# A change to a kernel

A Trainium2 kernel in raw Bass. Each change is traced through the code before it is run; then its result is given, and at the end why.

## The inputs

From the reference program:

~~~python
kernel_name = 'mk_gnn_resnorm_d4_gnn_r8_1c951b'
~~~

The reference program's inputs, by name, type and shape:

~~~text
x: float32 [12500, 32]
src: int32 [400000]
dst: int32 [400000]
edge_attr_3: float32 [400000, 3]
edge_weight: float32 [400000]
L0_gnn_W: float32 [32, 32]
L0_gnn_b: float32 [32]
L1_gnn_w: float32 [4, 32, 32]
L1_gnn_fc_w: float32 [1, 64]
L1_gnn_fc_b: float32 [1]
L1_gnn_bias: float32 [32]
L3_gnn_w1: float32 [1, 64]
L3_gnn_b1: float32 [64]
L3_gnn_w2: float32 [64, 384]
L3_gnn_b2: float32 [384]
~~~

## The kernel

This version passes the check below. Parts that the changes do not touch are left out, as marked.

~~~python
from contextlib import ExitStack, contextmanager
from math import pi, sqrt
import concourse.bass as bass
from concourse import mybir
F32 = mybir.dt.float32
I32 = mybir.dt.int32
U16 = mybir.dt.uint16
BF16 = mybir.dt.bfloat16
F16 = mybir.dt.float16
ALU = mybir.AluOpType
ACT = mybir.ActivationFunctionType
AX = mybir.AxisListType
P = 128
NODES = 12500
EDGES = 400000
F = 32
HEADS = 4
HIDDEN = 64
RADIAL = 384
BINS = -(-NODES // P)
LAST = NODES - (BINS - 1) * P
COLS = EDGES // P
PER = 4
GROUP = P * PER
SLOTS = 4
# ... lines 26 to 32 stand in the diff
TCOLS = TABLE // P
LISTED = {n: P * -(-(TURNS[n] * SLOTS * PIECES[n]) // P) for n in PIECES}
BY_DST = 8
FAR = 40
SRC_AT = F + 1 + HEADS
DST_AT = SRC_AT + 1
TRASH = EDGES + GROUP
BIG = 1e30
QUARTER = P // 4
EPS = 1e-5
BATCH = 7
LOT = 14
QUAD = P // F
MUL = 8
RANGE = 50.0
# ... lines 48 to 53 stand in the diff
STRIP = 16
STRIPS_A_TURN = 4
STRIPS = STRIPS_A_TURN * -(-(EDGES // P + BLOCKS * BINS - 1 + BLOCKS * (STRIP - 1)) // (STRIP * STRIPS_A_TURN))
STRIP_TURNS = STRIPS // STRIPS_A_TURN
LOT_TILES = STRIP // 2
TILE_COLS = STRIP * -(-STRIPS // P)
TILES = P * TILE_COLS
PARTS = 3
# ... lines 62 to 64 left out
    def sem(name):
        made.append(nc.alloc_semaphore(name))
        return made[-1]
    k.sem = sem
# ... lines 69 to 76 left out
class Steps:
    def __init__(self, engine, semaphore):
        self.engine, self.semaphore, self.n = engine, semaphore, 0
    def restart(self):
        self.engine.sem_clear(self.semaphore)
        self.n = 0
    def step(self, instruction):
        instruction.then_inc(self.semaphore, 1)
        self.n += 1
        return self.n
    def wait(self, n=None):
        self.engine.wait_ge(self.semaphore, self.n if n is None else n)
def spread(ap, axis, n):
    ap = ap.unsqueeze(axis)
    shape = list(ap.shape)
    shape[axis] = n
    return ap.broadcast_to(shape)
def windows(tile, first, dims):
    whole = tile[:]
    return bass.AP(whole.tensor, whole.offset + first, [list(whole.ap[0])] + [list(d) for d in dims])
def loop(engine, first, end):
    return engine.bass.Fori(first, end, engines=[engine.engine], head_slot={engine.engine: 0})
def turn(i, slot, of):
    return i * (SLOTS // of) + slot // of + 1
# ... lines 101 to 108 left out
def setup(nc, k):
    with stage(nc, k) as ctx:
# ... lines 111 to 117 left out
        def _(pool):
# ... lines 119 to 122 left out
            pool.memset(k.ident[:], 0.0).then_inc(cleared, 1)
            pool.memset(k.before[:], 1.0).then_inc(cleared, 1)
# ... lines 125 to 162 left out
def pack_edges(nc, k, q):
# ... lines 164 to 167 left out
    with stage(nc, k) as ctx:
# ... lines 169 to 176 left out
        sums = ctx.enter_context(nc.psum_tensor("dst_sums", [P, 2, 512], F32))
# ... lines 178 to 196 left out
        def _(sp):
# ... lines 198 to 203 left out
            def store_rows(c):
                sp.wait_ge(chunk_packed, c + 1)
                cut = slice(c * CHUNK, (c + 1) * CHUNK)
                sp.dma_start(k.edges_by_dst[0:EDGES, :].rearrange("(p t) w -> p t w", p=P)[:, cut, :],
                             k.rows[:, cut, :]).then_inc(rows_stored, 16)
# ... lines 209 to 217 left out
            sp.dma_start(k.edges_by_dst[EDGES:EDGES + GROUP, :].rearrange("(p j) w -> p j w", p=P),
                         tail[:, :, 0:BY_DST]).then_inc(tail_stored, 16)
# ... lines 220 to 302 left out
    def sb(n, shape, dt=F32):
        return ctx.enter_context(nc.sbuf_tensor(f"{name}_{n}", shape, dt))
    q = Memory()
    q.bins, q.mine = sb("bins", [P, COLS], BF16), sb("mine", [P, COLS], U16)
    q.signs = sb("signs", [P, BINS + 1])
    q.count, q.total, q.start, q.first = (sb(n, [P, BINS]) for n in ("count", "total", "start", "first"))
    q.pieces, q.last_piece, q.shift = (sb(n, [P, BINS]) for n in ("pieces", "last_piece", "shift"))
    q.pieces_i = sb("pieces_i", [P, BINS], I32)
    q.passed = sb("passed", [P, TCOLS, BINS - 1])
    q.bin_of, q.start_of, q.node_of = (sb(n, [P, TCOLS]) for n in ("bin_of", "start_of", "node_of"))
    q.entry = sb("entry_made", [P, 3, TCOLS], I32)
# ... lines 314 to 320 left out
def count_bins(act, k, q, steps, first=0, end=BINS + 1):
# ... lines 322 to 326 left out
def find_counts(dve, s, q, signed=BINS + 1):
    s.step(dve.tensor_scalar(q.signs[:, 0:signed], q.signs[:, 0:signed], float(COLS), 0.5, ALU.add, ALU.mult))
    s.wait()
    s.step(dve.tensor_tensor(q.count[:], q.signs[:, 0:BINS], q.signs[:, 1:BINS + 1], ALU.subtract))
    s.wait()
def sum_counts(pe, k, q, sums, summed):
    pe.matmul(sums[:, 0, 0:BINS], k.ones[:], q.count[:], start=True, stop=True)
    pe.matmul(sums[:, 1, 0:BINS], k.before[:], q.count[:], start=True, stop=True).then_inc(summed, 1)
def make_table(dve, s, k, q, sums, name):
    piece = GROUP // PIECES[name]
    one = k.ones[:, 0:1].broadcast_to([P, BINS])
    s.step(dve.tensor_copy(q.total[:], sums[:, 0, 0:BINS]))
    s.wait()
    s.step(dve.tensor_tensor_scan(q.start[:], one, q.total[:], 0.0, ALU.mult, ALU.add))
    s.wait()
    s.step(dve.tensor_tensor(q.start[:], q.start[:], q.total[:], ALU.subtract))
    s.wait()
    s.step(dve.scalar_tensor_tensor(q.first[:], q.start[:], -1.0, sums[:, 1, 0:BINS], ALU.add, ALU.add))
    s.step(dve.tensor_scalar(q.pieces_i[:], q.total[:], float(piece - 1), None, ALU.add))
    s.wait()
# ... lines 347 to 353 stand in the diff
    s.step(dve.tensor_tensor(q.shift[:], q.last_piece[:], q.pieces[:], ALU.subtract))
    s.wait()
    s.step(dve.scalar_tensor_tensor(q.shift[:], q.shift[:], -float(piece), q.start[:], ALU.mult, ALU.add))
    s.wait()
    s.step(dve.tensor_tensor(q.pieces[:, 0:BINS - 1], q.shift[:, 1:BINS], q.shift[:, 0:BINS - 1],
                             ALU.subtract))
    s.step(dve.tensor_tensor(q.passed[:], spread(q.last_piece[:, 0:BINS - 1], 1, TCOLS),
                             spread(k.piece_no[:], 2, BINS - 1), ALU.is_le))
# ... lines 362 to 364 left out
    s.step(dve.tensor_tensor(q.passed[:], q.passed[:], spread(q.pieces[:, 0:BINS - 1], 1, TCOLS), ALU.mult))
# ... lines 366 to 368 left out
    s.step(dve.scalar_tensor_tensor(q.start_of[:], k.piece_no[:], float(piece), q.start_of[:],
                                    ALU.mult, ALU.add))
    s.wait()
    s.step(dve.tensor_scalar(q.entry[:, 0, :], q.start_of[:], float(EDGES), None, ALU.min))
    s.step(dve.tensor_copy(q.entry[:, 1, :], q.bin_of[:]))
# ... lines 374 to 383 left out
def store_table(queue, k, q, name, made, stored):
    queue.wait_ge(made, 1)
    queue.dma_start(k.entry_dram[name].rearrange("e (p c) -> p e c", p=P), q.entry[:]).then_inc(stored, 16)
    queue.dma_start(k.node_dram[name].rearrange("(p c) -> p c", p=P), q.node_of[:]).then_inc(stored, 16)
    queue.wait_ge(stored, 32)
def load_table(queue, k, name, loaded):
    for n, row in enumerate(k.entry[name]):
        queue.dma_start(row, k.entry_dram[name][n:n + 1, 0:LISTED[name]]).then_inc(loaded, 16)
    queue.dma_start(k.first_node[name][:], k.node_dram[name][0:LISTED[name]].partition_broadcast(P)).then_inc(loaded, 16)
    queue.wait_ge(loaded, 16 * len(k.entry[name]) + 16)
# ... lines 394 to 420 left out
def scatter_memory(nc, k, ctx, width, name):
    m = Memory()
    m.index = [ctx.enter_context(nc.sbuf_tensor(f"{name}_index{s}", [P, HALF[s]], I32)) for s in range(2)]
    m.row = [ctx.enter_context(nc.sbuf_tensor(f"{name}_row{s}", [P, HALF[s], width], F32)) for s in range(2)]
# ... lines 425 to 427 left out
def stage_rows(sp, k, m, rows):
    def fetch(i, s):
        at = i * RUN + AT[s]
        sp.dma_start(m.index[s][:], k.place_i[:, bass.ds(at, HALF[s])]).then_inc(m.staged[s], 16)
        sp.dma_start(m.row[s][:], rows[:, bass.ds(at, HALF[s]), :]).then_inc(m.staged[s], 16)
# ... lines 433 to 449 left out
def order_by_dst(nc, k, q):
    with stage(nc, k) as ctx:
# ... lines 452 to 454 left out
        own, places_ready, copied, written = (k.sem(f"dst_{n}") for n in (
# ... lines 456 to 460 left out
        def _(sp):
            with sp.If(in_order(sp)):
                sp.nop()
            with sp.Else():
# ... lines 465 to 467 left out
                sp.dma_start(k.src_dram.rearrange("(p t) -> p t", p=P),
                             k.edges_by_dst[0:EDGES, 0].bitcast(I32).rearrange("(p t) -> p t", p=P),
                             allow_slow_non_contiguous=True).then_inc(copied, 16)
                sp.wait_ge(copied, 16)
# ... lines 472 to 505 left out
def values(nc, engine, row, first, n, most):
    return nc.values_load_multi_w_load_instructions(
        row[:, bass.ds(first, n)], engines=[engine], min_val=0, max_val=most,
        skip_runtime_bounds_check_because="the table is made within these bounds")[1]
# ... lines 510 to 512 left out
    at = values(nc, mybir.EngineType.SP, k.entry["by_dst"][0], (i * SLOTS + s) * HALVES, HALVES, EDGES)
# ... lines 514 to 516 left out
def bins_of(nc, engine, k, name, first, n):
    return values(nc, engine, k.entry[name][1], first, n, BINS - 1)
DEEP = 8
RING = 16
GROUPS = TURNS["by_dst"] * SLOTS
# ... lines 522 to 542 left out
def weighted_sum(nc, k, table, q):
    width = F + 1
    with stage(nc, k) as ctx:
        def sb(n, shape, count):
            return [ctx.enter_context(nc.sbuf_tensor(f"weighted_{n}{s}", shape, F32)) for s in range(count)]
        def sem(n, count):
            return [k.sem(f"weighted_{n}{s}") for s in range(count)]
        def nth(i, s):
            return i * (RING // DEEP) + s // DEEP
        rows = sb("rows", [P, PER, BY_DST], RING)
        far = sb("far", [P, PER, F], RING)
        hot = sb("hot", [P, PER, P], DEEP)
        message = sb("message", [P, PER, width], DEEP)
# ... lines 556 to 558 left out
        extra = ctx.enter_context(nc.psum_tensor("weighted_extra", [P, 512], F32))
        iota = extra[:, 0:P]
        sums = extra[:, P:3 * P].rearrange("p (c n) -> p c n", c=2)
        rows_in, gathered = (sem(n, RING) for n in ("rows_in", "gathered"))
        hot_ready, message_ready, added = (sem(n, DEEP) for n in ("hot_ready", "message_ready", "added"))
# ... lines 564 to 574 left out
        copied = k.sem("weighted_copied")
# ... lines 576 to 578 left out
        entry, first_node = k.entry["by_dst"], k.first_node["by_dst"]
# ... lines 580 to 584 left out
        def _(sp):
# ... lines 586 to 594 left out
            def one_turn(i, again, n=RING):
                for s in range(n):
                    if s % SLOTS == 0:
                        at = numbers(nc, mybir.EngineType.SP, entry[0], i, s, EDGES)
                    if again:
                        sp.wait_ge(added[s % DEEP], nth(i - 1, s) + 1)
# ... lines 601 to 607 left out
            sp.dma_start(k.place_dram[0:EDGES].rearrange("(p t) -> p t", p=P), q.place[:]).then_inc(places_saved, 16)
# ... lines 609 to 612 left out
        def _(pool):
            def one_turn(i, again, n=RING):
                pool.sem_clear(begun)
                for s in range(n):
                    pool.wait_ge(rows_in[s], (i + 1) * (16 * HALVES))
# ... lines 618 to 625 left out
        def _(dve):
# ... lines 627 to 630 left out
            for s in range(DEEP):
                dve.memset(message[s][:, :, F:width], 1.0).then_inc(ones_set, 1)
# ... lines 633 to 637 left out
            def select(i, s, again):
# ... lines 639 to 641 left out
                dve.wait_ge(rows_in[s], (i + 1) * (16 * HALVES))
# ... lines 643 to 646 left out
                if again or s >= DEEP:
                    dve.wait_ge(added[b], nth(i, s))
# ... lines 649 to 683 left out
            dve.tensor_copy(k.sums[:, 0:full * width].rearrange("p (b n) -> p b n", n=PER_BANK * width),
                            total[:, 0:BINS // PER_BANK, 0:PER_BANK * width]).then_inc(copied, 1)
            dve.tensor_copy(k.sums[:, full * width:],
                            total[:, BINS // PER_BANK, 0:(BINS - full) * width]).then_inc(copied, 1)
            dve.wait_ge(copied, 2)
        @block.tensor
        def _(pe):
            pe.wait_ge(zeroed, 1)
            open_sums(pe, total, zeros)
            def one_turn(i, n=RING):
                for s in range(n):
# ... lines 695 to 698 left out
                    pe.wait_ge(message_ready[b], nth(i, s) + 1)
# ... lines 700 to 756 left out
def cut_tiles(nc, k):
    BATCH_COLS, LOOKED = 6, 2 * BINS + 1
    BATCHES = TILE_COLS // BATCH_COLS
    with stage(nc, k) as ctx:
        def sb(n, shape, dt=F32):
            return ctx.enter_context(nc.sbuf_tensor(f"cut_{n}", shape, dt))
        by_block = sb("by_block", [BINS, BLOCKS])
        cell = sb("cell", [BLOCKS, BINS])
        total, ends, start, last, crossed, upto = (
            sb(n, [BLOCKS, BINS]) for n in ("total", "ends", "start", "last", "crossed", "upto"))
# ... lines 767 to 776 left out
        turned, before, summed, based = (
            ctx.enter_context(nc.psum_tensor(f"cut_{n}", [P, 512], F32)) for n in ("turned", "before", "summed", "based"))
        found = [ctx.enter_context(nc.psum_tensor(f"cut_found{c}", [P, BATCH_COLS // 2, 512], F32)) for c in range(1)]
        own, numbered, gathered, in_rows, in_columns, added, rounded, placed, marked, looked_up, taken, stored = (
# ... lines 781 to 912 left out
def fill_tiles(nc, k, listed):
# ... lines 914 to 916 left out
    with stage(nc, k) as ctx:
# ... lines 918 to 920 left out
        turned = [ctx.enter_context(nc.psum_tensor(f"tile_turned{c}", [P, CHUNK, P], F32)) for c in range(2)]
        gathered, local, source_ready, destination_ready, in_psum, copied, listed_in, stored = (
# ... lines 923 to 983 left out
def hop_sum(nc, k, number):
    LOTS = 2 * STRIPS_A_TURN
    HOTS, TURNED, ROWS, SUMS = 2, 4, 2, 4
    BANK_TILES = LOT_TILES // 2
    with nc.sbuf_tensor(f"hop_{number}_sums", [PARTS * F, BLOCKS * WIDE], F32) as sums:
        with stage(nc, k) as ctx:
            def sb(n, shape, dt, count):
                return [ctx.enter_context(nc.sbuf_tensor(f"hop_{number}_{n}{q}", shape, dt)) for q in range(count)]
            def sem(n, count):
                return [k.sem(f"hop_{number}_{n}{q}") for q in range(count)]
# ... lines 994 to 997 left out
            hot = [hots[:, q] for q in range(HOTS)]
# ... lines 999 to 1051 left out
            def _(dve):
                steps = Steps(dve, own)
                part = [parts[:, :, n * F:(n + 1) * F] for n in range(PARTS)]
# ... lines 1055 to 1090 left out
                def added(i, s):
# ... lines 1092 to 1123 left out
            def _(pe):
# ... lines 1125 to 1146 left out
                def bins(i, s, half):
# ... lines 1148 to 1185 left out
        with stage(nc, k) as ctx:
# ... lines 1187 to 1191 left out
            def _(dve):
# ... lines 1193 to 1198 left out
                rows = k.hop_rows[:].rearrange("p b f -> p (b f)")
# ... lines 1200 to 1208 left out
def push_rows(nc, k):
    with stage(nc, k) as ctx:
        def sb(n, shape, count, dt=F32):
            return [ctx.enter_context(nc.sbuf_tensor(f"push_{n}{s}", shape, dt)) for s in range(count)]
        def sem(n, count):
            return [k.sem(f"push_{n}{s}") for s in range(count)]
# ... lines 1215 to 1240 left out
        entry = k.entry["by_dst"]
# ... lines 1242 to 1385 left out
def project_parts(nc, k, ctx, name, memory, source, depth, weights, width, finish):
    BATCHES = BINS // BATCH
    def sem(n):
        return k.sem(f"{name}_{n}")
    staged = [ctx.enter_context(nc.sbuf_tensor(f"{name}_staged{c}", [P, BATCH, depth], F32)) for c in range(2)]
    turned = [ctx.enter_context(nc.sbuf_tensor(f"{name}_turned{c}", [depth, BATCH, P], F32)) for c in range(2)]
    turned_ps, out = memory
    rows_staged, rows_turned, copied, multiplied = sem("rows_staged"), sem("rows_turned"), sem("copied"), sem("multiplied")
# ... lines 1394 to 1431 left out
def project_quads(nc, k, ctx, name, memory, rows, weights, width, finish, stage_rows=None):
    LOTS = BINS // LOT
    def sem(n):
        return k.sem(f"{name}_{n}")
    turned = [ctx.enter_context(nc.sbuf_tensor(f"{name}_turned{c}", [P, 512], F32)) for c in range(2)]
    turned_ps, out = memory
    rows_ready, rows_turned, copied, multiplied, finished = (
        sem(n) for n in ("rows_ready", "rows_turned", "copied", "multiplied", "finished"))
# ... lines 1440 to 1472 left out
    def scalar(act):
        for n in range(LOTS):
            act.wait_ge(rows_turned, n + 1)
            whole, _, bins = quads[-1]
# ... lines 1477 to 1493 left out
def normalize_parts(nc, k, ctx, name, before=None, after=None):
# ... lines 1495 to 1528 left out
def normalize(nc, k, name, before=None, after=None, store=()):
# ... lines 1530 to 1548 left out
def first_update_parts(nc, k, ctx):
    sums = k.sums[:].rearrange("p (b w) -> p b w", w=F + 1)
# ... lines 1551 to 1560 left out
    def after(dve, s):
# ... lines 1562 to 1594 left out
def bound_parts(nc, k, ctx):
    extremes = ctx.enter_context(nc.sbuf_tensor("extremes", [P, 2 * HEADS], F32))
    extreme = ctx.enter_context(nc.sbuf_tensor("extreme", [2 * HEADS, 1], F32))
    width = ctx.enter_context(nc.sbuf_tensor("score_width", [P, HEADS + 1], F32))
    reach = ctx.enter_context(nc.sbuf_tensor("score_reach", [P, BINS, HEADS], F32))
    turned = ctx.enter_context(nc.psum_tensor("extremes_turned", [P, 512], F32))
# ... lines 1601 to 1636 left out
def attend(nc, k):
    W = F + 1
    def turn(i, slot, of):
        return i * (SRC_DEEP // of) + slot // of + 1
    with stage(nc, k) as ctx:
        def sb(n, shape, dt, count):
            return [ctx.enter_context(nc.sbuf_tensor(f"att_{n}{s}", shape, dt)) for s in range(count)]
        def sem(n, count):
            return [k.sem(f"att_{n}{s}") for s in range(count)]
# ... lines 1646 to 1655 left out
        part = [ctx.enter_context(nc.psum_tensor(f"att_part{s}", [P, 512], F32)) for s in range(2)]
# ... lines 1657 to 1664 left out
        message_ready, part_ready, part_free = sem("message_ready", 2), sem("part_ready", 2), sem("part_free", 2)
# ... lines 1666 to 1671 left out
        hot, absent = sb("hot", [P, PER, P], F32, 2), sb("absent", [P, PER, P], F32, 2)
# ... lines 1673 to 1684 left out
        message = [message_all[:, s] for s in range(2)]
# ... lines 1686 to 1708 left out
        entry, first_node = k.entry["by_src"], k.first_node["by_src"]
# ... lines 1710 to 1728 left out
        def general_vector(dve):
# ... lines 1730 to 1803 left out
            def accumulate(i, s, at):
                c = s % 2
                own_steps.restart()
                sums = k.attention[:, bass.ds(at * (HEADS * W), HEADS * W)]
                own_steps.step(dve.tensor_tensor(scaled[:], sums.rearrange("p (h w) -> p h w", h=HEADS),
                                                 spread(rescale[c][:], 2, W), ALU.mult))
                dve.wait_ge(part_ready[c], turn(i, s, 2))
                own_steps.wait()
                own_steps.step(dve.tensor_tensor(sums, scaled[:].rearrange("p h w -> p (h w)"),
                                                 part[c][:, 0:HEADS * W], ALU.add))
                own_steps.wait()
                dve.sem_inc(part_free[c], 1)
# ... lines 1816 to 1830 left out
        def general_tensor(pe):
# ... lines 1832 to 1860 left out
            def sum_nodes(i, s):
                c = s % 2
                pe.wait_ge(message_ready[c], turn(i, s, 2))
                pe.wait_ge(part_free[c], turn(i, s, 2))
                for j in range(PER):
                    last = pe.matmul(part[c][:, 0:HEADS * W], hot[c][:, j, :], message[c][:, j, :],
                                     start=(j == 0), stop=(j == PER - 1))
                last.then_inc(part_ready[c], 1)
# ... lines 1869 to 1878 left out
        def general_scalar(act):
            def hide(i, s):
                c = s % 2
                act.wait_ge(hot_ready[c], turn(i, s, 2))
                act.activation(absent[c][:], hot[c][:], ACT.Copy, bias=-BIG, scale=BIG).then_inc(absent_ready[c], 1)
            def copy_hot(i, s):
                c = s % 2
                act.wait_ge(hot_in_psum[c], turn(i, s, 2))
                act.copy(hot_turned[c][:], hot_ps[:]).then_inc(hot_copied[c], 1)
            def exponents(i, s):
                c = s % 2
                act.wait_ge(terms_ready[c], turn(i, s, 2))
                act.activation(rescale[c][:], top[c][:, 3, :], ACT.Exp)
                act.wait_ge(score_ready[c], turn(i, s, 2))
# ... lines 1893 to 1901 left out
        def bounded_vector(dve):
# ... lines 1903 to 1956 left out
            def messages(i, q):
                dve.wait_ge(p_share_ready[q % 2], nth(i, q))
                dve.tensor_tensor(
                    message_pair(q).rearrange("p j (h w) -> p j h w", h=HEADS),
                    spread(far_pair(q)[:, :, :, 0:W].rearrange("p g j w -> p (g j) w"), 2, HEADS),
                    spread(p_share[q % 2][:], 3, W), ALU.mult).then_inc(p_message_ready[q % 2], 1)
# ... lines 1963 to 1966 left out
            def bins(first, n):
                return bins_of(nc, mybir.EngineType.DVE, k, "by_src", first, n)
            def accumulate(i, q, g, at):
                dve.wait_ge(p_part_ready[q % 2], nth(i, q))
                sums = k.attention[:, bass.ds(at * (HEADS * W), HEADS * W)]
                return step(dve.tensor_tensor(sums, sums, part[q % 2][:, g * HEADS * W:(g + 1) * HEADS * W], ALU.add))
            def one_pair(i, q, first, last, at, n_local):
# ... lines 1974 to 1985 left out
                if at is not None:
                    wait(n_first)
                    n_added = accumulate(i, q - 2, 1, at[1])
# ... lines 1989 to 1994 left out
                if at is not None:
                    wait(n_added)
# ... lines 1997 to 2019 left out
            for n in range(2):
                wait(accumulate(i, q - 1 + n, 0, at[2 * n]))
                wait(accumulate(i, q - 1 + n, 1, at[2 * n + 1]))
        def bounded_tensor(pe):
# ... lines 2024 to 2031 left out
            def spread_terms(i, q, first):
                if not (first and q < 2):
                    pe.wait_ge(p_terms_read[q % 2], nth(i, q) - 1)
                for s in range(2 * q, 2 * q + 2):
                    b = s % SLOTS
                    pe.wait_ge(b_node_ready[b], turn(i, s, SLOTS))
                    pe.wait_ge(b_hot_copied[b], turn(i, s, SLOTS))
# ... lines 2039 to 2045 left out
            def sum_nodes(i, q):
                pe.wait_ge(p_message_ready[q % 2], nth(i, q))
                pe.wait_ge(p_hot_widened[q % 2], nth(i, q))
                pe.wait_ge(p_part_free[q % 2], nth(i, q))
                for g in range(2):
                    for j in range(PER):
                        last = pe.matmul(part[q % 2][:, g * HEADS * W:(g + 1) * HEADS * W], hot_pair(q)[:, g, j, :],
                                         message_pair(q)[:, g * PER + j, :], start=(j == 0), stop=(j == PER - 1))
                last.then_inc(p_part_ready[q % 2], 1)
# ... lines 2055 to 2065 left out
        def bounded_scalar(act):
            def copy_hots(i, q):
                for s in range(2 * q, 2 * q + 2):
                    b = s % SLOTS
                    act.wait_ge(b_hot_in_psum[b], turn(i, s, SLOTS))
                    act.copy(turned_short(b), short_ps(b)).then_inc(b_hot_copied[b], 1)
# ... lines 2072 to 2128 left out
def attention_update(nc, k):
    W = F + 1
    sums = k.attention[:].rearrange("p (b h w) -> p b h w", h=HEADS, w=W)
    def source(dve, s, i, staged):
        part = sums[:, bass.ds(i * BATCH, BATCH), :, :]
# ... lines 2134 to 2159 left out
    def after(dve, s):
# ... lines 2161 to 2173 left out
def after_hops(nc, k):
    def before(dve, s):
# ... lines 2176 to 2179 left out
    with nc.sbuf_tensor("rows_of_conv", [P, BINS, CONV], F32) as table:
        def after(dve, s):
# ... lines 2182 to 2220 left out
def convolve(nc, k):
    with stage(nc, k) as ctx:
        def sb(n, shape, count):
            return [ctx.enter_context(nc.sbuf_tensor(f"conv_{n}{s}", shape, F32)) for s in range(count)]
        def sem(n, count):
            return [k.sem(f"conv_{n}{s}") for s in range(count)]
        rows = sb("rows", [P, PER, BY_DST], SLOTS)
        far = sb("far", [P, PER, CONV], SLOTS)
        weights = sb("weights", [HIDDEN, P, PER], SLOTS)
        hidden = sb("hidden", [P, P, PER], 2)
        away = sb("away", [P, PER, P], 1)[0]
        hot = sb("hot", [P, PER, P], 2)
# ... lines 2233 to 2247 stand in the diff
        hidden_ready = sem("hidden_ready", 2)
# ... lines 2249 to 2259 stand in the diff
                sp.sem_inc(rows_free[s], 1)
                sp.sem_inc(weights_free[s], 1)
            with loop(sp, 0, TURNS["by_dst"]) as i:
                for s in range(SLOTS):
                    sp.wait_ge(rows_free[s], 1)
                    sp.sem_clear(rows_free[s])
                    load_pieces(nc, sp, k, i, s, rows[s], rows_in[s])
# ... lines 2267 to 2272 left out
        def _(pool):
# ... lines 2274 to 2281 left out
            def gather_and_fold(s, fold=True):
                pool.wait_ge(rows_in[s], 16 * HALVES)
# ... lines 2284 to 2290 left out
            def fold_products():
                pool.wait_ge(products_made, 1)
                pool.sem_clear(products_made)
                pool.tensor_tensor(folded_a[:], products_a[:, :, :, 0:MUL], products_a[:, :, :, MUL:2 * MUL],
# ... lines 2295 to 2299 left out
            with loop(pool, 1, TURNS["by_dst"]):
                for s in range(SLOTS):
                    gather_and_fold(s)
            for s in range(AHEAD):
                fold_products()
        @block.scalar
        def _(act):
            for c in range(2):
                act.activation(hidden[c][HIDDEN:P, :, :],
# ... lines 2309 to 2314 stand in the diff
                if again:
                    act.wait_ge(radial_ready[c], turn(i, s - 2, 2))
                act.activation(hidden[c][0:HIDDEN, :, :], weights[slot][:], ACT.Relu,
                               bias=k.b3a[:], scale=k.w3a[:]).then_inc(hidden_ready[c], 1)
            def hidden_done(i, s):
                act.wait_ge(hidden_ready[s % 2], turn(i, s, 2))
                act.sem_inc(weights_free[s % SLOTS], 1)
            def one_turn(i, first, last):
                for s in range(SLOTS):
                    c = s % 2
                    ahead = not (last and s == SLOTS - 1)
                    if ahead:
                        hide(i, s + 1, again=not (first and s == 0))
# ... lines 2328 to 2334 stand in the diff
                    act.wait_ge(copied, 3)
                    act.sem_inc(taken[s], 1)
                    act.sem_inc(far_free[s], 1)
                    act.sem_inc(rows_free[s], 1)
                    for j in range(PER):
                        act.activation(away[:, j, :], k.iota[:], ACT.Abs,
                                       bias=k.local[:, bass.ds((i * SLOTS + s) * PER + j, 1)],
                                       scale=-1.0).then_inc(copied, 1)
# ... lines 2343 to 2349 stand in the diff
                    act.sem_clear(copied)
# ... lines 2351 to 2361 stand in the diff
                pe.wait_ge(radial_free[c], turn(i, s, 2))
                for j in range(PER):
                    pe.matmul(radial_a[:, c, j, :], hidden[c][:, :, j], k.radial[:, 0:256], start=True, stop=True)
# ... lines 2365 to 2407 stand in the diff
                return spread(around[s % SLOTS][:, :, 0, :], 3, MUL)
            def turn_vectors(s):
# ... lines 2410 to 2452 stand in the diff
                                                   turned[c][:, :, 0].rearrange("p j o v -> p j v o"), AX.X, ALU.add))
                n_crossed = step(dve.tensor_tensor(pair[s][:, :, :, MUL:BLOCK], turned[c][:, :, 1], turned[c][:, :, 2],
                                                   ALU.subtract))
# ... lines 2456 to 2462 stand in the diff
                    products_a[:], radial_a[:, c].rearrange("p j (q m) -> p j q m", m=2 * MUL),
                    spread(factors[s][:], 2, 2 * MUL), ALU.mult))
                if before:
# ... lines 2466 to 2472 stand in the diff
                                  spread(pair[s][:].rearrange("p j o m -> p (j o) m"), 2, MUL), ALU.mult
# ... lines 2474 to 2502 stand in the diff
        s.step(dve.tensor_tensor(vectors, vectors,
                                 sums[:, :, MUL:F].rearrange("p b (o u) -> p b u o", o=3), ALU.add))
        s.wait()
    normalize(nc, k, "norm3", before=before, store=[(k.out, k.x)])
def gnn_kernel(nc, x, src, dst, edge_attr_3, edge_weight, L0_gnn_W, L0_gnn_b, L1_gnn_w, L1_gnn_fc_w,
               L1_gnn_fc_b, L1_gnn_bias, L3_gnn_w1, L3_gnn_b1, L3_gnn_w2, L3_gnn_b2, out):
# ... lines 2509 to 2516 left out
    k.edges_by_dst = dram("edges_by_dst", [EDGES + GROUP, BY_DST], F32)
    k.rows_by_src = dram("rows_by_src", [TRASH + RING * GROUP, FAR], F32)
    k.src_dram = dram("src_by_dst", [EDGES], I32)
    k.place_dram = dram("place_by_dst", [EDGES + GROUP], F32)
    k.local_dram = dram("local_by_group", [GROUPS, GROUP], F32)
    k.weight_by_group = dram("weight_by_group", [TURNS["by_dst"] * SLOTS, GROUP], F32)
# ... lines 2523 to 2529 left out
    with ExitStack() as ctx:
        def sb(name, shape, dt=F32):
            return ctx.enter_context(nc.sbuf_tensor(name, shape, dt))
        k.iota, k.ident, k.before, k.ones = (sb(n, [P, P]) for n in ("iota", "ident", "before", "ones"))
# ... lines 2534 to 2544 left out
        k.entry, k.first_node = {}, {}
# ... lines 2546 to 2549 left out
        k.update = sb("update", [P, LOT, F])
        setup(nc, k)
        k.place_i = ctx.enter_context(nc.sbuf_tensor("place_i", [P, COLS], I32))
        with ExitStack() as sorting:
            k.rows = sorting.enter_context(nc.sbuf_tensor("rows_by_dst", [P, COLS, BY_DST], F32))
            by_dst = sort_memory(nc, sorting, "dst")
# ... lines 2556 to 2565 left out
        with nc.sbuf_tensor("source_of_edge", [P, GROUPS * PER], I32) as k.source, \
                nc.sbuf_tensor("first_node_by_dst", [P, LISTED["by_dst"]], F32) as k.first_node["by_dst"], \
                nc.sbuf_tensor("sums_first", [P, BINS * (F + 1)], F32) as k.sums, \
                nc.sbuf_tensor("far_rows_sb", [P, BINS, FAR], F32) as k.far_rows:
            keep_table(nc, k, "by_dst")
            with ExitStack() as sorting:
                by_src = sort_memory(nc, sorting, "src")
                by_src.place = sorting.enter_context(nc.sbuf_tensor("src_place", [P, COLS], F32))
                by_src.running = sorting.enter_context(nc.sbuf_tensor("src_running", [P, COLS], F32))
# ... lines 2575 to 2577 left out
        with nc.sbuf_tensor("hop_rows", [P, BINS, F], F32) as k.hop_rows:
            with nc.sbuf_tensor("attention", [P, BINS * HEADS * (F + 1)], F32) as k.attention, \
                    nc.sbuf_tensor("denominator", [P, BATCH, HEADS], F32) as k.denominator, \
                    nc.sbuf_tensor("share", [P, BATCH, HEADS], F32) as k.share:
                attend(nc, k)
                attention_update(nc, k)
            with nc.sbuf_tensor("window_of_tile", [P, TILE_COLS], I32) as k.tile_window, \
                    nc.sbuf_tensor("first_source_of_tile", [P, TILE_COLS], F32) as k.tile_source, \
                    nc.sbuf_tensor("first_destination_of_tile", [P, TILE_COLS], F32) as k.tile_destination:
                cut_tiles(nc, k)
                fill_tiles(nc, k, listed)
            for n in range(2):
                hop_sum(nc, k, n)
                if n == 0:
# ... lines 2592 to 2598 stand in the diff
        "L1_gnn_fc_b", "L1_gnn_bias", "L3_gnn_w1", "L3_gnn_b1", "L3_gnn_w2", "L3_gnn_b2"]
def kernel(**inputs):
    import numpy as _np
    import concourse.bacc as _bacc
    from concourse import mybir as _mybir
    from concourse.bass_utils import run_bass_kernel_spmd as _run
# ... lines 2605 to 2615 left out
~~~

## The check

Each version is built for the chip and then run in the instruction-level simulator with its race detector on. The run must end, and the outputs must be finite and agree with the reference within bounds. A version can fail by a data race, a semaphore race, a deadlock, NaN or inf, wrong values, a read of memory that it has not written, or a refusal by the build. The simulator fills memory that was never written with NaN and refuses most reads of bytes that still belong to an earlier tile. The race detector takes semaphore waits and drains, with what follows from them, as order. Queue order serves between TensorE's matmuls and transposes, except in the row-tile case below; on another engine it does not order a compute instruction's write after an earlier compute instruction's read, whatever the distance. It also counts as data races, when nothing orders them, two engines on one PSUM bank and 32-partition quadrant, reads included; two matmuls from different row tiles of one tiling mode into one bank and quadrant; and two Pool instructions in which different Q7 cores both read or both write the same 16 partitions, the cores being counted from each operand's start partition. A wait on an engine's compute instruction covers its earlier compute instructions. Most reads of SBUF or PSUM bytes last written under another tensor's name are refused, padding included.

## Change 1, to the kernel above

~~~diff
--- before.py
+++ after.py
@@ -26,7 +26,7 @@
 PIECES = {"by_dst": 4, "by_src": 1}
 def turns_for(pieces):
     piece = GROUP // pieces
-    return -(-((EDGES + BINS * (piece - 1)) // piece) // (pieces * SLOTS))
+    return -(-((EDGES + BINS * piece) // piece) // (pieces * SLOTS))
 TURNS = {name: turns_for(pieces) for name, pieces in PIECES.items()}
 HALVES, PIECE, COLUMNS = PIECES["by_dst"], GROUP // PIECES["by_dst"], PER // PIECES["by_dst"]
 TABLE = P * -(-max(TURNS[n] * SLOTS * PIECES[n] for n in PIECES) // P)
@@ -48,6 +48,7 @@
 AHEAD = 2
 BLOCK = 2 * MUL
 CONV = MUL + 7 * MUL
+OPEN = 2 * PIECES["by_dst"]
 WIDE = 512
 BLOCKS = -(-NODES // WIDE)
 BINS_PER_BLOCK = WIDE // P
@@ -347,7 +348,7 @@
     s.step(dve.tensor_scalar(q.pieces_i[:], q.pieces_i[:], piece.bit_length() - 1, None,
                              ALU.logical_shift_right))
     s.wait()
-    s.step(dve.tensor_copy(q.pieces[:], q.pieces_i[:]))
+    s.step(dve.tensor_scalar(q.pieces[:], q.pieces_i[:], 1.0, None, ALU.max))
     s.wait()
     s.step(dve.tensor_tensor_scan(q.last_piece[:], one, q.pieces[:], 0.0, ALU.mult, ALU.add))
     s.wait()
@@ -2233,15 +2234,22 @@
         turned = sb("turned", [P, PER, 3, 3, MUL], 2)
         factors = sb("factors", [P, PER, 2 * MUL], SLOTS)
         pair = sb("pair", [P, PER, 3, BLOCK], SLOTS)
-        around = sb("around", [P, PER, 3, 3], SLOTS)
         products_a = sb("products_a", [P, PER, 2 * MUL, 2 * MUL], 1)[0]
         folded_a = sb("folded_a", [P, PER, 2 * MUL, MUL], 1)[0]
         products_b = sb("products_b", [P, PER, 3, MUL, BLOCK], 1)[0]
         message = sb("message", [P, PER, 5, MUL], 2)
-        sum_b = sb("sum_b", [P, PER, 3, MUL], 2)
         radial_a = ctx.enter_context(nc.psum_tensor("conv_radial_a", [P, 2, PER, 256], F32))
         radial_b = ctx.enter_context(nc.psum_tensor("conv_radial_b", [P, 2, PER, 128], F32))
-        part = [ctx.enter_context(nc.psum_tensor(f"conv_part{s}", [P, 512], F32)) for s in range(2)]
+        kept = ctx.enter_context(nc.psum_tensor("conv_kept", [P, 512], F32))
+        around_of, sum_of = PER * 9, PER * 3 * MUL
+        around = [kept[:, n * around_of:(n + 1) * around_of].rearrange("p (j a o) -> p j a o", j=PER, a=3)
+                  for n in range(SLOTS)]
+        sum_b = [kept[:, n * sum_of + SLOTS * around_of:(n + 1) * sum_of + SLOTS * around_of].rearrange(
+            "p (j o u) -> p j o u", j=PER, o=3) for n in range(2)]
+        opened = ctx.enter_context(nc.psum_tensor("conv_opened", [P, 2, OPEN * F], F32))
+        steps_set = sem("steps_set", 1)[0]
+        bins_kept = sem("bins_kept", 1)[0]
+        bin_row = k.entry["by_dst"][1]
         rows_in, rows_free = sem("rows_in", SLOTS), sem("rows_free", SLOTS)
         gathered, far_free = sem("gathered", SLOTS), sem("far_free", SLOTS)
         weights_in, weights_free = sem("weights_in", SLOTS), sem("weights_free", SLOTS)
@@ -2249,11 +2257,16 @@
         radial_ready, radial_free = sem("radial_ready", 2), sem("radial_free", 2)
         taken, used = sem("taken", SLOTS), sem("used", SLOTS)
         hot_ready = sem("hot_ready", 2)
-        message_ready, part_ready, part_free = sem("message_ready", 2), sem("part_ready", 2), sem("part_free", 2)
+        message_ready, part_ready = sem("message_ready", 2), sem("part_ready", 2)
         products_made, folded = sem("products_made", 1)[0], sem("folded", 1)[0]
         own, copied, ones_set = (sem(n, 1)[0] for n in ("vector_steps", "scalar_steps", "ones_set"))
         block = ctx.enter_context(nc.Block())
-        entry, first_node = k.entry["by_dst"], k.first_node["by_dst"]
+        def piece_at(i, s):
+            return (i * SLOTS + s) * HALVES
+        def first_bin(engine, i, s):
+            return values(nc, engine, bin_row, piece_at(i, s), 1, BINS - 1)[0]
+        def open_bins(first):
+            return k.sums[:, bass.ds(first * (F + 1), OPEN * (F + 1))].rearrange("p (b w) -> p b w", w=F + 1)[:, :, 0:F]
         @block.sync
         def _(sp):
             for s in range(SLOTS):
@@ -2309,6 +2322,11 @@
                                k.ident[HIDDEN:P, HIDDEN:HIDDEN + 1].unsqueeze(2).broadcast_to([P - HIDDEN, P, PER]),
                                ACT.Copy).then_inc(ones_set, 1)
             act.wait_ge(ones_set, 2)
+            def keep_bins(i, s):
+                w = s // 2
+                act.wait_ge(part_ready[1], turn(i, s, 2))
+                act.copy(open_bins(first_bin(mybir.EngineType.Activation, i, s - 1)),
+                         opened[:, w % 2, :].rearrange("p (b w) -> p b w", w=F)).then_inc(bins_kept, 1)
             def hide(i, s, again):
                 c, slot = s % 2, s % SLOTS
                 act.wait_ge(weights_in[slot], (i + s // SLOTS) * 16 + 16)
@@ -2328,7 +2346,7 @@
                     act.wait_ge(gathered[s], (i + 1) * (16 * PER))
                     if not first:
                         act.wait_ge(used[s], i)
-                    act.copy(around[s][:], windows(rows[s], 3, [(BY_DST, PER), (1, 3), (1, 3)])).then_inc(copied, 1)
+                    act.copy(around[s], windows(rows[s], 3, [(BY_DST, PER), (1, 3), (1, 3)])).then_inc(copied, 1)
                     act.copy(pair[s][:, :, :, 0:MUL], far[s][:, :, MUL:4 * MUL].rearrange("p j (o m) -> p j o m", m=MUL)
                              ).then_inc(copied, 1)
                     act.copy(factors[s][:, :, 0:MUL], far[s][:, :, 0:MUL]).then_inc(copied, 1)
@@ -2343,7 +2361,13 @@
                     if ahead:
                         hidden_done(i, s + 1)
                     if not (first and s < 2):
-                        act.wait_ge(part_ready[c], turn(i, s - 2, 2))
+                        if c:
+                            if s == 1:
+                                keep_bins(i - 1, SLOTS - 1)
+                            else:
+                                keep_bins(i, s - 2)
+                        else:
+                            act.wait_ge(part_ready[0], turn(i, s - 2, 2))
                     act.wait_ge(copied, 3 + PER)
                     act.activation(hot[c][:], away[:], ACT.Relu, bias=k.ones[:, 0:1], scale=-1.0
                                    ).then_inc(hot_ready[c], 1)
@@ -2351,11 +2375,15 @@
                     act.wait_ge(hot_ready[c], turn(i, s, 2))
             hide(0, 0, again=False)
             hidden_done(0, 0)
+            act.wait_ge(steps_set, 1)
             turns(act, TURNS["by_dst"], one_turn)
+            keep_bins(TURNS["by_dst"] - 1, SLOTS - 1)
+            act.wait_ge(bins_kept, TURNS["by_dst"] * (SLOTS // 2))
         @block.tensor
         def _(pe):
             for c in range(2):
                 pe.sem_inc(radial_free[c], 1)
+            pe.wait_ge(steps_set, 1)
             def radial(i, s):
                 c = s % 2
                 pe.wait_ge(hidden_ready[c], turn(i, s, 2))
@@ -2365,43 +2393,61 @@
                     last = pe.matmul(radial_b[:, c, j, :], hidden[c][:, :, j], k.radial[:, 256:384],
                                      start=True, stop=True)
                 last.then_inc(radial_ready[c], 1)
-            def sum_nodes(i, s):
+            def open_window(i, s, first):
+                if not (first and s == 0):
+                    pe.wait_ge(bins_kept, i * (SLOTS // 2) + s // 2)
+                pe.matmul(opened[:, s // 2, :], k.ident[:], open_bins(first_bin(mybir.EngineType.PE, i, s)),
+                          start=True, stop=False)
+            def columns_of(i, s, skipped):
+                return [0] * skipped + [*values(nc, mybir.EngineType.PE, bin_row, piece_at(i, s) + skipped,
+                                                HALVES - skipped, (OPEN - 1) * F)]
+            def sum_nodes(i, s, first):
                 c = s % 2
+                at = columns_of(i, s, 1 - c)
+                if c == 0:
+                    open_window(i, s, first)
                 pe.wait_ge(hot_ready[c], turn(i, s, 2))
                 pe.wait_ge(message_ready[c], turn(i, s, 2))
-                pe.wait_ge(part_free[c], turn(i, s, 2))
                 for j in range(PER):
-                    h = j // COLUMNS
-                    last = pe.matmul(part[c][:, h * F:(h + 1) * F], hot[c][:, j, :],
-                                     message[c][:, j, 0:4, :].rearrange("p a u -> p (a u)"),
-                                     start=(j % COLUMNS == 0), stop=(j % COLUMNS == COLUMNS - 1))
+                    last = pe.matmul(opened[:, s // 2, bass.ds(at[j // COLUMNS], F)], hot[c][:, j, :],
+                                     message[c][:, j, 0:4, :].rearrange("p a u -> p (a u)"), start=False,
+                                     stop=(c == 1 and j == PER - 1))
                 last.then_inc(part_ready[c], 1)
             def one_turn(i, first, last):
                 for s in range(SLOTS):
                     if not (last and s == SLOTS - 1):
                         radial(i, s + 1)
-                    if not (first and s == 0):
-                        sum_nodes(i, s - 1)
+                    if s:
+                        sum_nodes(i, s - 1, first)
+                    elif not first:
+                        sum_nodes(i - 1, SLOTS - 1, False)
             radial(0, 0)
             turns(pe, TURNS["by_dst"], one_turn)
-            sum_nodes(TURNS["by_dst"] - 1, SLOTS - 1)
+            sum_nodes(TURNS["by_dst"] - 1, SLOTS - 1, False)
         @block.vector
         def _(dve):
             steps = Steps(dve, own)
             step, wait = steps.step, steps.wait
             step(dve.memset(k.sums[:], 0.0))
+            by_window = bin_row[:, 0:GROUPS * HALVES].rearrange("a (w n) -> a w n", n=OPEN)
+            later = by_window[:, :, 1:OPEN]
+            step(dve.tensor_tensor(later, later, by_window[:, :, 0:1].broadcast_to([1, GROUPS // 2, OPEN - 1]),
+                                   ALU.subtract))
             wait()
-            for c in range(2):
-                dve.sem_inc(part_free[c], 1)
-            def finish_a(i, s):
+            step(dve.tensor_scalar(later, later, float(F), None, ALU.mult))
+            wait()
+            dve.sem_inc(steps_set, 1)
+            def finish_a(i, s, again):
                 c = s % 2
+                if again:
+                    dve.wait_ge(part_ready[c], turn(i, s - 2, 2))
                 dve.wait_ge(folded, i * SLOTS + s + 1)
                 return step(dve.tensor_reduce(
                     message[c][:, :, 0:5:4, :], folded_a[:].rearrange("p j (h q) m -> p j h q m", h=2),
                     AX.X, ALU.add))
             def finish_b(i, s):
                 dve.wait_ge(radial_free[s % 2], turn(i, s, 2) + 1)
-                return step(dve.tensor_reduce(sum_b[s % 2][:].rearrange("p j o u -> p (j o u)"),
+                return step(dve.tensor_reduce(kept[:, s % 2 * sum_of + SLOTS * around_of:(s % 2 + 1) * sum_of + SLOTS * around_of],
                                               products_b[:].rearrange("p j o u m -> p (j o u) m"),
                                               AX.X, ALU.add))
             def direction(s):
@@ -2410,43 +2456,24 @@
                 return step(dve.tensor_tensor(
                     turned[s % 2][:].rearrange("p j n o m -> p (j n o m)"),
                     windows(far[s], MUL, [(CONV, PER), (2 * MUL, 3), (1, 3 * MUL)]),
-                    windows(around[s], 0, [(1, PER * 9), (0, MUL)]), ALU.mult))
+                    spread(kept[:, s * around_of:(s + 1) * around_of], 2, MUL), ALU.mult))
             def vector_out(s):
                 return message[s % 2][:, :, 1:4, :]
             def along_r(s):
                 return step(dve.tensor_tensor(vector_out(s), direction(s),
                                               spread(message[s % 2][:, :, 4, :], 2, 3), ALU.mult))
             def add_own(s):
-                dve.tensor_tensor(vector_out(s), vector_out(s), sum_b[s % 2][:],
+                dve.tensor_tensor(vector_out(s), vector_out(s), sum_b[s % 2],
                                   ALU.add).then_inc(message_ready[s % 2], 1)
-            def accumulate(i, s, h, at):
-                c = s % 2
-                dve.wait_ge(part_ready[c], turn(i, s, 2))
-                sums = k.sums[:, bass.ds(at * (F + 1), F)]
-                return step(dve.tensor_tensor(sums, sums, part[c][:, h * F:(h + 1) * F], ALU.add))
-            def one_group(i, s, before, added, pending):
+            def one_group(i, s, before, again):
                 c = s % 2
                 p = s - 1
-                def add_piece(h, after):
-                    if not added:
-                        return None
-                    if after is not None:
-                        wait(after)
-                    return accumulate(i, s - 2, h, bins[h])
                 dve.wait_ge(gathered[s], (i + 1) * (16 * PER))
                 dve.wait_ge(taken[s], i + 1)
                 n_turned = turn_vectors(s)
-                if pending is not None:
-                    wait(pending)
-                    dve.sem_inc(part_free[p % 2], 1)
                 if before:
                     n_sum = finish_b(i, p)
-                if added:
-                    bins = bins_of(nc, mybir.EngineType.DVE, k, "by_dst", (i * SLOTS + s - 2) * HALVES, HALVES)
-                n_added = add_piece(0, None)
-                if before:
-                    n_a = finish_a(i, p)
-                n_added = add_piece(1, n_added)
+                    n_a = finish_a(i, p, again)
                 wait(n_turned)
                 dve.sem_inc(far_free[s], 1)
                 n_factors = step(dve.tensor_reduce(factors[s][:, :, MUL:2 * MUL],
@@ -2456,7 +2483,6 @@
                 if before:
                     wait(n_a)
                     n_out = along_r(p)
-                n_added = add_piece(2, n_added)
                 dve.wait_ge(radial_ready[c], turn(i, s, 2))
                 wait(n_factors)
                 n_products = step(dve.tensor_tensor(
@@ -2466,7 +2492,6 @@
                     wait(max(n_out, n_sum))
                     dve.sem_inc(used[p % SLOTS], 1)
                     add_own(p)
-                n_added = add_piece(3, n_added)
                 wait(n_crossed)
                 dve.tensor_tensor(products_b[:].rearrange("p j o u m -> p (j o u m)"),
                                   spread(radial_b[:, c], 2, 3),
@@ -2474,29 +2499,20 @@
                                   ).then_inc(radial_free[c], 1)
                 wait(n_products)
                 dve.sem_inc(products_made, 1)
-                return n_added
             def one_turn(i, first, last):
                 steps.restart()
-                pending = None
                 for s in range(SLOTS):
-                    pending = one_group(i, s, before=not (first and s == 0), added=not (first and s < 2),
-                                        pending=pending)
+                    one_group(i, s, before=not (first and s == 0), again=not (first and s < 3))
                 wait()
-                dve.sem_inc(part_free[(SLOTS - 1) % 2], 1)
             turns(dve, TURNS["by_dst"], one_turn)
             steps.restart()
             i, s = TURNS["by_dst"] - 1, SLOTS - 1
             finish_b(i, s)
-            wait(finish_a(i, s))
+            wait(finish_a(i, s, True))
             wait(along_r(s))
             add_own(s)
-            for n in (s - 1, s):
-                bins = bins_of(nc, mybir.EngineType.DVE, k, "by_dst", (i * SLOTS + n) * HALVES, HALVES)
-                for h in range(HALVES):
-                    accumulate(i, n, h, bins[h])
-                    wait()
 def last_update(nc, k):
-    sums = k.sums[:].rearrange("p (b w) -> p b w", w=F + 1)[:, :, 0:F]
+    sums = k.sums[:, 0:BINS * (F + 1)].rearrange("p (b w) -> p b w", w=F + 1)[:, :, 0:F]
     def before(dve, s):
         s.step(dve.tensor_tensor(k.x[:, :, 0:MUL], k.x[:, :, 0:MUL], sums[:, :, 0:MUL], ALU.add))
         vectors = k.x[:, :, MUL:F].rearrange("p b (u o) -> p b u o", o=3)
@@ -2592,7 +2608,7 @@
                     between_hops(nc, k)
             after_hops(nc, k)
             radial_weights(nc, k)
-        with nc.sbuf_tensor("sums", [P, BINS * (F + 1)], F32) as k.sums:
+        with nc.sbuf_tensor("sums", [P, (BINS + OPEN - 1) * (F + 1)], F32) as k.sums:
             convolve(nc, k)
             last_update(nc, k)
 _INS = ["x", "src", "dst", "edge_attr_3", "edge_weight", "L0_gnn_W", "L0_gnn_b", "L1_gnn_w", "L1_gnn_fc_w",
~~~

### Trace

1. The hunks, in the diff's order.
   - `turns_for`: the bound on pieces becomes `BINS * piece`. This touches TURNS, TABLE and LISTED.
   - `OPEN = 2 * PIECES["by_dst"]` = 8.
   - `make_table`: every bin gets at least one piece.
   - `convolve` allocations: `around` and `sum_b` leave SBUF for slices of a PSUM tensor `kept`. `part` is replaced by `opened`. `steps_set` and `bins_kept` are added, and `part_free` is dropped.
   - Helpers `piece_at`, `first_bin` and `open_bins` address `bin_row` and `k.sums`.
   - Scalar: `keep_bins` copies `opened` into `k.sums`, and `around[s]` is now written in PSUM.
   - Tensor: `open_window` loads sums through the identity, and `sum_nodes` accumulates at a register offset.
   - Vector: `bin_row` is rewritten as column steps, `accumulate` is removed, and `finish_a` gains a `part_ready` wait. `finish_b`, `turn_vectors` and `add_own` use `kept`.
   - `last_update` slices `k.sums`, and `sums` grows by 7 bins.

2. Table sizes. BINS = 98. For by_dst the piece is 128: (400000 + 98*128)//128 = 3223, and over 16 this rounds up to 202 turns. The old form gave 3222, also 202. For by_src the piece is 512: 879 over 4 rounds up to 220, as before. With `ALU.max` at 1, a bin holding c edges has at most (c+128)/128 pieces, so the bound covers the empty bins too. This closes.

3. PSUM space. `radial_a` is 2*4*256*4 = 8192 bytes, 4 banks. `radial_b` is 4096 bytes, 2 banks. `kept` is 2048 bytes, 1 bank. `opened` is 2*256*4 = 2048 bytes, 1 bank. The total is 8 banks, which fits. Inside `kept`, `around` takes 4*36 = 144 floats and `sum_b` 2*96 = 192, so 336 of 512 are used.

4. Column steps. GROUPS*HALVES = 202*4*4 = 3232, and LISTED is 3328, so the slice fits. Vector turns columns 1..7 of each window into (bin - first bin)*32. Can a step exceed 224, the bound `(OPEN - 1) * F`? Each bin has at least one piece, so eight successive pieces advance at most seven bins. The offset 224 plus 32 columns ends at 256. Tensor and Scalar wait on `steps_set`, raised after both Vector instructions and the memset are waited for. `open_bins` reaches bin 97+7 = 104, the last of the 105 bins in the enlarged `sums`, all zeroed by the memset. This closes.

5. Is accumulation in `opened` sound when both windows share one bank? `open_window` has `start=True`, which clears the bank's written bits and sets them on the 256 columns of its own window. Later matmuls with `start=False` fall in those columns and add. For s=2, `pe.wait_ge(bins_kept, i * (SLOTS // 2) + s // 2)` waits for 2i+1, which is window 0 of turn i copied out. For s=0 of turn i it waits for 2i, every earlier window. So clearing the other window's bits harms nothing finished.
   Scalar reads only after `act.wait_ge(part_ready[1], ...)`, the second group of the window. Tensor touches the bank next only after `bins_kept`, so the bank is never shared at once by Tensor and Scalar. The read of `k.sums` in the next window also follows that semaphore.

6. Deadlock? On Tensor at s=3, `radial(i, 4)` needs Scalar's hide in group 3, which needs `radial_ready` of group 2, already issued at Tensor s=1. Then `sum_nodes(i, 2)` needs window 0 kept. Scalar does that in its group 3 after `part_ready[1]` of group 1, issued at Tensor s=2. Vector's new wait for p is on group p-2: at s=0, p=-1, the value is turn(i,-3,2) = 2i-1, the count of odd groups through 4i-3. For p=2 it needs group 0. No cycle shows in the printed lines.

7. Does removing `part_free` lose an order? Its role was to keep Tensor off a part still being read. `bins_kept` replaces it, and Vector no longer reads `part`. Reuse of `message[c]` is guarded by the new `part_ready` wait in `finish_a`, and `along_r`, which writes the rest, comes after `finish_a` on its steps. This closes.

8. Operands on `kept`. The product in `turn_vectors` takes `far` in SBUF and `kept` in PSUM. `add_own` takes `message` in SBUF and `sum_b` in PSUM. One PSUM tensor input each is legal, and the writes are float32.

9. Who touches the bank of `kept`, and when? Scalar writes with `act.copy(around[s], windows(rows[s], ...))`. Vector reads in `turn_vectors(s)` and `direction`, writes in `finish_b` and reads in `add_own`. The Trainium skill's PSUM page states that two engines in one bank and quadrant at once collide, even at disjoint columns, and that reads count. In SBUF, four separate slots of `around` needed only slot-wise order: `taken[s]` for the reader and `used[s]` for the next writer one turn later. In one bank every Scalar write needs order against every Vector access.

10. Trip by hand, first turn. Scalar, group 0: wait `gathered[0]`, copy `around[0]`, two more copies, `act.wait_ge(copied, 3)`, `act.sem_inc(taken[0], 1)`, the four Abs instructions, the hot. Group 1: `hide(0, 2)` waits `radial_ready[0]` = 1, which comes from Tensor. Then it waits `gathered[1]` and issues the copy into `around[1]`. `first` skips the `used` wait, and `part_ready` is skipped for s < 2.
    Vector, group 0: `dve.wait_ge(taken[0], 1)`, then `turn_vectors(0)` reads `kept[:, 0:36]` over all partitions. Could something order this read against Scalar's copy of `around[1]`? Vector waits only on `taken[0]`, raised before that copy, so the copy need not precede the read.

11. The other direction: does Scalar's copy in group 1 wait for anything Vector does after `turn_vectors(0)`? `radial_ready` for group 0 needs `radial_free[0]` at 1, the initial increment by Tensor itself. `gathered[1]` comes from Pool, some of whose lines are left out. The printed tail folds AHEAD = 2 products after the loop, so gathers run two groups ahead of folds, and gather 1 does not follow the fold of group 0. `far_free[1]` concerns the slot of group 1, not group 0. No path leads from `turn_vectors(0)` to that copy.

12. Middle trip, group s+1 on Scalar. Its waits reach `part_ready` of group s-2, hence `add_own(s-2)` in Vector's group s-1; `radial_ready` of group s, hence `products_b` of group s-2; and `used[s+1]` from the previous turn. None reaches Vector's group s, where `turn_vectors(s)` reads, `finish_b(i, s-1)` writes `sum_b` and `direction(s-1)` reads the same bank. The conflict repeats in every turn, on all four quadrants.

13. Weighing. The sums window, its bin steps, the space and the waits on `bins_kept` all close. The bank shared by Scalar's `around` copies and Vector's accesses to `kept` has no order, beginning with `around[1]` against `turn_vectors(0)`. It does not depend on data, and a detector that works from semaphore order meets it on the first turn. Register pressure or a builder rule on the register-offset output is a smaller, unseen risk. The forecast is a data race through a PSUM bank conflict.

Verdict before the run: it fails with a data race (chance of passing: 5 in 100).

### Result

The version failed with a data race.

~~~text
PsumBankConflict: PSUM bank conflict (core 0): Activation WRITE(conv_kept) and the earlier DVE READ(conv_kept) both use PSUM bank 6, partitions 0-31, and nothing orders them: the earlier instruction is DVE instruction #23898 and engine Activation is only synchronized with DVE instructions through #23897.
Prior Instruction I-25935 : DVE TensorTensor wait:S[conv_taken0]>=1 out=[dt.float32@conv_turned0_set:[[288, 128], [1, 288]]] in=[dt.float32@conv_far0_set+8:[[256, 128], [64, 4], [16, 3], [1, 24]], dt.float32@conv_kept_set:[[512, 128], [1, 36], [0, 8]]] op=AluOpType.mult  update:S[conv_vector_steps0]++1
Current Instruction I-24822 : ACT TensorCopy wait:S[conv_gathered1]>=64 out=[dt.float32@conv_kept_set+36:[[512, 128], [1, 36]]] in=[dt.float32@conv_rows1_set+3:[[32, 128], [8, 4], [1, 3], [1, 3]]]  update:S[conv_scalar_steps0]++1
~~~

## Trying a fix

Steps 9 to 11 found it. DVE #23898, I-25935, is `turn_vectors(0)` reading `conv_kept` after `conv_taken0`; I-24822 is Scalar's copy to offset 36, `around[1]`, after `conv_gathered1` reaches 64. Both use bank 6, and Scalar is synchronized only through #23897. `around` needs SBUF.

~~~diff
--- before.py
+++ after.py
@@ -2243,6 +2243,5 @@
         kept = ctx.enter_context(nc.psum_tensor("conv_kept", [P, 512], F32))
         around_of, sum_of = PER * 9, PER * 3 * MUL
-        around = [kept[:, n * around_of:(n + 1) * around_of].rearrange("p (j a o) -> p j a o", j=PER, a=3)
-                  for n in range(SLOTS)]
+        around = sb("around", [P, PER, 3, 3], SLOTS)
         sum_b = [kept[:, n * sum_of + SLOTS * around_of:(n + 1) * sum_of + SLOTS * around_of].rearrange(
             "p (j o u) -> p j o u", j=PER, o=3) for n in range(2)]
@@ -2347,5 +2346,5 @@
                     if not first:
                         act.wait_ge(used[s], i)
-                    act.copy(around[s], windows(rows[s], 3, [(BY_DST, PER), (1, 3), (1, 3)])).then_inc(copied, 1)
+                    act.copy(around[s][:], windows(rows[s], 3, [(BY_DST, PER), (1, 3), (1, 3)])).then_inc(copied, 1)
                     act.copy(pair[s][:, :, :, 0:MUL], far[s][:, :, MUL:4 * MUL].rearrange("p j (o m) -> p j o m", m=MUL)
                              ).then_inc(copied, 1)
@@ -2457,5 +2456,5 @@
                     turned[s % 2][:].rearrange("p j n o m -> p (j n o m)"),
                     windows(far[s], MUL, [(CONV, PER), (2 * MUL, 3), (1, 3 * MUL)]),
-                    spread(kept[:, s * around_of:(s + 1) * around_of], 2, MUL), ALU.mult))
+                    windows(around[s], 0, [(1, PER * 9), (0, MUL)]), ALU.mult))
             def vector_out(s):
                 return message[s % 2][:, :, 1:4, :]
~~~

Only Vector now touches `kept`, while `taken` and `used` order each SBUF slot of `around`. The wait in `finish_b` on the previous `products_b` covers the older `add_own` read. Against the original, SBUF grows by 924 - 768 = 156 bytes a partition, which likely fits. The main risk is a hidden fault in `opened`, first exercised further on; its waits on `part_ready` and `bins_kept` recount correctly. Chance of passing: 83 in 100.

The patched version passed the check.

The run confirms that the patch cures the fault: Scalar no longer writes the bank of `kept`. It gives up the move of `around` to PSUM, 576 bytes a partition, and keeps the rest of the change. "`around` needs SBUF" is too strong: ordering or keeping on one engine every access to that bank would also do. The patched version was not run on a chip. No other printed place needs mending.

## Why change 1 failed

The deciding rule, stated by the check and by the Trainium skill's PSUM page, goes by bank and 32-partition quadrant, so disjoint columns do not help. In the kernel before the change `around` was in SBUF, with one slot per group of a turn, guarded by `taken` and `used`; neighbouring groups used different slots and needed no order.

On a chip, an overlap would do harm: for a write against a read the page measures PSUM_COLLISION and mostly wrong data in the read, while the write lands intact. That is not run for this kernel.

The trace in hindsight. The forecast was right, and steps 9 to 11 decided it.

Step 10's "Vector waits only on `taken[0]`" leaves out `dve.wait_ge(gathered[s], ...)`, which orders nothing against Scalar's copy of `around[1]`. Recounted: 202 and 220 turns, 3232 of 3328 entries, 8 banks, 336 of 512 floats, 105 bins. In the patched version the slices of `sum_b` alone fill 192 floats of `kept`.

Step 11 rests partly on left-out Pool lines, reading the gather distance from the printed tail; the message settles it for group 1. Step 12's list of Scalar's waits leaves out `gathered` of group s+1, which comes through those Pool lines too. Its repeat in later turns is likely, but the failing run stopped before it could show it. Step 13's doubt about the build is settled, since the version built and reached the race. The trace named no second fault, and the run of the patched version met none.

To carry over. When small buffers move from SBUF into one PSUM bank, check every pair of accesses from different engines by bank and quadrant, because slot-wise semaphores that sufficed in SBUF do not order neighbouring slots there.
